# A change to a kernel

A Trainium2 kernel in raw Bass. Each change is traced through the code before it is run; then its result is given, and at the end why.

## The inputs

The reference program's inputs, by name, type and shape:

~~~text
L0_attn_x: float32 [8, 512, 128]
L0_attn_Wq: float32 [128, 128]
L0_attn_bq: float32 [128]
L0_attn_Wk: float32 [128, 8]
L0_attn_bk: float32 [8]
L0_attn_Wv: float32 [128, 8]
L0_attn_bv: float32 [8]
L0_attn_Wo: float32 [128, 128]
L0_attn_bo: float32 [128]
L0_ffn_Wqkv: float32 [6, 128, 3072]
L0_ffn_q_scale: float32 [6, 64]
L0_ffn_k_scale: float32 [6, 64]
L0_ffn_Wo: float32 [6, 1024, 128]
L0_ffn_ln_g: float32 [6, 128]
L0_ffn_ln_b: float32 [6, 128]
L0_ffn_W1: float32 [6, 128, 682]
L0_ffn_b1: float32 [6, 682]
L0_ffn_W2: float32 [6, 341, 128]
L0_ffn_b2: float32 [6, 128]
~~~

## The kernel

This version passes the check below. Parts that the changes do not touch are left out, as marked.

~~~python
from contextlib import ExitStack
import numpy as np
import concourse.bass as bass
from concourse.bass import OrderedEngineSet
from concourse import mybir
from concourse.alu_op_type import AluOpType as ALU
ACT = mybir.ActivationFunctionType
AX = mybir.AxisListType
F32 = mybir.dt.float32
F32R = mybir.dt.float32r
BF16 = mybir.dt.bfloat16
P = 128
B, S, D = 8, 512, 128
TILES = S // P
MQA_H, MQA_D = 16, 8
DEPTH, H, DH = 6, 16, 64
INNER = H * DH
WINDOW = 32
FF = int(D * 4 * 2 / 3)
FC = -(-FF // P)
# ... lines 21 to 26 stand in the diff
L2_EPS2 = 1e-24
class Events:
    def __init__(self, semaphore, per):
        self.sem, self.per = semaphore, per
    def at(self, k, cycle):
        return cycle * self.per + (self.per + k)
def rotary_tables():
    half = np.arange(0, DH, 2, dtype=np.float32)
    inv_freq = (np.float32(1.0) / np.power(np.float32(10000.0), half / np.float32(DH))).astype(np.float32)
    t = np.arange(S, dtype=np.float32)
    freqs = (t[:, None] * inv_freq[None, :]).astype(np.float32)
    base = ((half + np.float32(0.4 * DH)) / np.float32(1.4 * DH)).astype(np.float32)
    power = ((t - S // 2) / np.float32(WINDOW // 2)).astype(np.float32)
    scale = np.power(base[None, :].astype(np.float64), power[:, None].astype(np.float64))
    cos, sin = np.cos(freqs.astype(np.float64)), np.sin(freqs.astype(np.float64))
    both = lambda a, b: np.concatenate([a, b], -1)
    return np.stack([both(cos * scale, cos * scale), both(sin * scale, -sin * scale),
                     both(cos / scale, cos / scale), both(sin / scale, -sin / scale)]).astype(np.float32)
def constants_stage(nc, c, x_in, credits, arrived):
    with ExitStack() as ctx:
        zeroed = ctx.enter_context(nc.semaphore("zeroed"))
        selected = ctx.enter_context(nc.semaphore("selected"))
        loaded = ctx.enter_context(nc.semaphore("loaded"))
        spread = ctx.enter_context(nc.semaphore("spread"))
        block = ctx.enter_context(nc.Block())
        @block.sync
        def _(sp):
            for b in range(B):
                sp.dma_start(c["x_tok"][:, b * TILES:(b + 1) * TILES, :],
# ... lines 56 to 62 stand in the diff
                    sp.dma_start(c[mask][rows, :], c["mask_win"][0:WINDOW, :]).then_inc(spread, 16)
            sp.wait_ge(loaded, 16 * B)
            sp.wait_ge(spread, 16 * 2 * (P // WINDOW - 1))
        @block.vector
        def _(dve):
            nc.vector.memset(arrived["w1"][:, :, :], 0.0)
            nc.vector.memset(arrived["w2"][:, FC - 1, :], 0.0)
            nc.vector.memset(arrived["b1"][:, :, :], 0.0)
            nc.vector.memset(c["ones"][:, :], 1.0)
            nc.vector.memset(c["mean_of"][:, :], 1.0 / D)
            nc.vector.memset(c["minus_half"][:, :], -0.5)
            nc.vector.memset(c["least"][:, 0, :], L2_EPS2 / (QK_SCALE * QK_SCALE))
            nc.vector.memset(c["least"][:, 1, :], L2_EPS2)
# ... lines 76 to 82 stand in the diff
        def _(pool):
            pool.wait_ge(zeroed, 1)
            step = [0]
            def select(out, pattern, compare, base, fill, channel):
                nc.gpsimd.affine_select(out=out, in_=out, compare_op=compare, fill=fill, base=base,
                                        pattern=pattern, channel_multiplier=channel).then_inc(selected, 1)
                step[0] += 1
# ... lines 90 to 97 stand in the diff
                select(own, [[0, 8], [-1, 2 * WINDOW]], ALU.is_ge, WINDOW, MASKED, 1)
            select(c["mask_first"][0:WINDOW, :].rearrange("p (h k) -> p h k", k=2 * WINDOW),
                   [[0, 8], [1, 2 * WINDOW]], ALU.is_ge, -WINDOW, MASKED, 0)
SLOTS = 32
AHEAD = 5
GROUPS = MQA_H * SLOTS // P
PER_GROUP = MQA_H // GROUPS
QKV_W = D + 2 * MQA_D
SCORE_SCALE = float(np.float32(1.0) / np.sqrt(np.float32(MQA_D)))
PROB_AT = {0: 0, 1: 512, 3: 896, 2: 1024}
PROB_BANKS = ((0,), (1, 3), (2,))
PROBS_W = 1280
def mqa_events(sem):
    return {
        **{f"{name}{k}": Events(sem(f"a_{name}{k}"), n) for name, n in (("stats", 2), ("var", 1), ("rstd", 1))
           for k in range(3)},
        "v": Events(sem("a_v"), 1),
        "xn": Events(sem("a_xn"), 1), "xnT_full": Events(sem("a_xnT_full"), 1), "xnT": Events(sem("a_xnT"), 1),
        "qkv_full": Events(sem("a_qkv_full"), 2), "hi": Events(sem("a_hi"), 2), "lo": Events(sem("a_lo"), 2),
        "t1_full": Events(sem("a_t1_full"), 5), "t1": Events(sem("a_t1"), 5),
        "s_full": Events(sem("a_s_full"), MQA_H * TILES), "s_max": Events(sem("a_s_max"), MQA_H * TILES),
# ... lines 119 to 124 stand in the diff
        "attn": Events(sem("a_attn"), GROUPS),
        "oT_full": Events(sem("a_oT_full"), 1), "oT": Events(sem("a_oT"), 1), "proj": Events(sem("a_proj"), 1),
        "o": Events(sem("a_o"), 1), "x2": Events(sem("a_x2"), 1), "y": Events(sem("a_y"), 1),
        "yT_full": Events(sem("a_yT_full"), 1), "yT": Events(sem("a_yT"), 1),
    }
def mqa_stage(nc, c, e, weights, residual, first_layer):
    with ExitStack() as ctx:
        def sb(name, shape, dt=F32):
            return ctx.enter_context(nc.sbuf_tensor(name, shape, dt))
        def bank(name):
            return ctx.enter_context(nc.psum_tensor(name, [P, 512], F32))
        wqkv = sb("a_wqkv", [P, QKV_W])
        bqkv = sb("a_bqkv", [1, QKV_W])
        wo, bo = sb("a_wo", [P, D]), sb("a_bo", [1, D])
        stat6, stat = sb("a_stat6", [P, 3, TILES, 6]), sb("a_stat", [P, 3, TILES, 2])
        var, rstd = sb("a_varb", [P, 3, TILES]), sb("a_rstdb", [P, 3, TILES])
        xn, xnT = sb("a_xnb", [P, TILES, D]), sb("a_xnTb", [P, S])
        qa = sb("a_qa", [P, TILES, MQA_H, SLOTS], F32R)
        ka = sb("a_ka", [P, TILES, PER_GROUP, SLOTS], F32R)
        va = sb("a_va", [P, TILES, SLOTS])
        qT0 = sb("a_qT0", [P, GROUPS, S], F32R)
        qT1 = sb("a_qT1", [P, GROUPS, S], F32R)
        kT = sb("a_kT", [P, PER_GROUP, S], F32R)
        kT1 = sb("a_kT1", [P, PER_GROUP, S], F32R)
        v_next = sb("a_v_next", [P, TILES, MQA_D])
        row_max = sb("a_row_max", [P, TILES, MQA_H])
        probs = sb("a_probs", [P, 2, PER_GROUP, PROBS_W])
        pv = sb("a_pvb", [P, S])
# ... lines 153 to 159 stand in the diff
        pv_bank = bank("a_pv_bank")
# ... lines 161 to 166 stand in the diff
        pvT = turn[1][:, :].rearrange("p (t h s) -> p t h s", t=TILES, h=PER_GROUP)
        def each(eng, sequence, next_sequence=lambda: None):
            sequence(0, first=True)
            next_sequence()
            with eng.Fori(1, B - 1) as b:
                sequence(b)
            next_sequence()
            sequence(B - 1, last=True)
        @block.sync
        def _(sp):
            at = 0
            for w, b_, n in (("Wq", "bq", D), ("Wk", "bk", MQA_D), ("Wv", "bv", MQA_D)):
                sp.dma_start(wqkv[:, at:at + n], weights[w]).then_inc(w_loaded, 16)
                sp.dma_start(bqkv[:, at:at + n], weights[b_].rearrange("(a n) -> a n", a=1)).then_inc(w_loaded, 16)
                at += n
            sp.dma_start(wo[:, :], weights["Wo"]).then_inc(w_loaded, 16)
            sp.dma_start(bo[:, :], weights["bo"].rearrange("(a n) -> a n", a=1)).then_inc(w_loaded, 16)
            sp.wait_ge(w_loaded, 16 * 8)
            first_layer(sp)
            with sp.Fori(0, B) as b:
                sp.wait_ge(w_loaded, 16 * 8)
                sp.wait_ge(e["x2"].sem, e["x2"].at(1, b))
                sp.dma_start(residual[:, bass.ds(b * TILES, TILES), :], x_tok[:, bass.ds(b * TILES, TILES), :])\
                    .then_inc(stored, 16)
            sp.wait_ge(stored, 16 * B)
        @block.gpsimd
        def _(pool):
            nc.gpsimd.memset(va[:, :, :], 0.0)
            nc.gpsimd.memset(qa[:, :, :, :].bitcast(F32), 0.0)
            nc.gpsimd.memset(kT[:, :, :].bitcast(F32), 0.0)
            nc.gpsimd.memset(ka[:, :, :, :].bitcast(F32), 0.0).then_inc(padded, 1)
            pool.wait_ge(padded, 1)
            nc.gpsimd.memset(ka[:, :, :, 24:26].bitcast(F32), 1.0)
            nc.gpsimd.memset(va[:, :, MQA_D:MQA_D + 1], 1.0).then_inc(padded, 1)
            def inverse_deviation(norm, b):
                pool.wait_ge(e[f"var{norm}"].sem, e[f"var{norm}"].at(1, b))
                nc.gpsimd.tensor_tensor(rstd[:, norm, :], var[:, norm, :], c["minus_half"][:, 0:TILES],
                                        ALU.pow).then_inc(e[f"rstd{norm}"].sem, 1)
            def keys_again(b):
                pool.wait_ge(e["t1"].sem, e["t1"].at(1, b))
                pool.wait_ge(e["st_full"].sem, e["st_full"].at(0, b))
                blocks = lambda keys: keys[:, :, :].rearrange("p i (t n) -> p (i t) n", n=P)
# ... lines 209 to 221 stand in the diff
            inverse_deviation(1, B - 1)
            inverse_deviation(2, B - 1)
        @block.tensor
        def _(pe):
            pe.wait_ge(w_loaded, 16 * 8)
            pe.wait_ge(padded, 2)
            def scores(b, g, i, qt):
                s = (g * PER_GROUP + i) * TILES + qt
# ... lines 230 to 238 stand in the diff
                at = 0
# ... lines 240 to 254 stand in the diff
                for i in range(PER_GROUP):
                    last = nc.tensor.matmul(pv_bank[32 * i:32 * i + 32, kt * P:S], va[:, kt, :],
                                            probs[:, g % 2, i, PROB_AT[kt]:PROB_AT[kt] + S - kt * P],
                                            start=(kt == 0), stop=(kt == TILES - 1))
                if kt == TILES - 1:
                    last.then_inc(e["pv_full"].sem, 1)
            def turn_with_max(b, g):
                pe.wait_ge(e["m"].sem, e["m"].at(g + 1, b))
                turned(b, 0, stacked(g), "t2_full", ("t2", g + 1, 0))
            def head(b, shifted=None, for_max=None, weighted=None, between=None):
                for what, k in (("T", 0), ("S", 0), ("T", 1), ("S", 1), ("T", 2), ("S", 2), ("V", 0), ("S", 3)):
                    if what == "T" and shifted:
                        scoresT(b, *shifted, k)
                    elif what == "S" and for_max:
                        scores(*for_max, k)
                    elif what == "V" and weighted:
                        for kt in weighted[1]:
                            weighted_values(b, weighted[0], kt)
                    if (what, k) == ("S", 1) and between:
                        between()
            user = {}
            def free(bank_, b):
                if bank_ in user:
                    name, k, ahead = user[bank_]
                    pe.wait_ge(e[name].sem, e[name].at(k, b + ahead))
            def next_sequence():
                for bank_, (name, k, ahead) in user.items():
                    user[bank_] = (name, k, ahead - 1)
            def turned(b, bank_, sources, full, used):
                free(bank_, b)
                for t, source in enumerate(sources):
                    last = nc.tensor.transpose(turn[bank_][:, t * P:(t + 1) * P], source, ident[:, :])
                last.then_inc(e[full].sem, 1)
                user[bank_] = used
            def turn_values(b, g):
                pe.wait_ge(e["pv"].sem, e["pv"].at(g + 1, b))
                turned(b, 1, [pv[:, t * P:(t + 1) * P] for t in range(TILES)], "pvT_full", ("attn", g + 1, 0))
            def turn_xn(b):
                pe.wait_ge(e["xn"].sem, e["xn"].at(1, b + 1))
                turned(b, 0, [xn[:, t, :] for t in range(TILES)], "xnT_full", ("xnT", 1, 1))
            def project(b, u):
                pe.wait_ge(e["xnT"].sem, e["xnT"].at(1, b + 1))
                free(0, b)
                for t in (2 * u, 2 * u + 1):
                    out = turn[0][:, (t % 2) * QKV_W:(t % 2 + 1) * QKV_W]
                    nc.tensor.matmul(out, xnT[:, t * P:(t + 1) * P], wqkv[:, :], start=True, stop=False)
                    last = nc.tensor.matmul(out, ones[0:1, 0:P], bqkv[0:1, :], start=False, stop=True)
                last.then_inc(e["qkv_full"].sem, 1)
                user[0] = ("lo", u + 1, 1)
            def stacked(g):
                return [qa[:, t, g * PER_GROUP:(g + 1) * PER_GROUP, :].bitcast(F32).rearrange("p r s -> p (r s)")
# ... lines 306 to 312 left out
            def turn_attn(b):
                pe.wait_ge(e["attn"].sem, e["attn"].at(GROUPS, b))
# ... lines 315 to 327 left out
            def sequence(b, first=False, last=False):
                pe.wait_ge(e["k1"].sem, e["k1"].at(1, b))
                pe.wait_ge(e["t1"].sem, e["t1"].at(5, b))
                for g in range(GROUPS):
                    pe.wait_ge(e["t2"].sem, e["t2"].at(g + 1, b))
                    for i in range(PER_GROUP):
                        h = g * PER_GROUP + i
                        then = h + AHEAD
                        head(b, shifted=(g, i), weighted=(g - 1, (i,)) if g else None,
                             for_max=(b, then // PER_GROUP, then % PER_GROUP) if then < MQA_H else None,
                             between=(lambda: turn_with_max(b, g + 1)) if i == 3 and g + 1 < GROUPS else None)
                        if g >= 2 and i == 0:
                            turn_values(b, g - 2)
                        if (g, i) == (1, 1) and not first:
# ... lines 342 to 352 left out
                if last:
                    turn_values(b, GROUPS - 2)
                    head(b, weighted=(GROUPS - 1, range(TILES)))
                    turn_values(b, GROUPS - 1)
# ... lines 357 to 361 left out
                head(b, for_max=(b + 1, 0, 0), weighted=(GROUPS - 1, (0, 1)))
                turn_values(b, GROUPS - 2)
                head(b, for_max=(b + 1, 0, 1), weighted=(GROUPS - 1, (2, 3)), between=lambda: turn_queries(b, 1))
                head(b, for_max=(b + 1, 0, 2), between=lambda: turn_queries(b, 2))
                turn_values(b, GROUPS - 1)
# ... lines 367 to 378 left out
            for g in range(GROUPS):
                turn_queries(-1, g)
            pe.wait_ge(e["t1"].sem, e["t1"].at(3, 0))
            for i in range(PER_GROUP):
# ... lines 383 to 387 left out
        def _(act):
# ... lines 389 to 391 left out
            def exps(b, g, i):
                h = g * PER_GROUP + i
                for n_bank, (at, n) in enumerate(((0, 512), (512, 512), (1024, 256))):
# ... lines 395 to 397 left out
                    nc.scalar.activation(probs[:, g % 2, i, at:at + n], scoreT[n_bank][:, 0:n], ACT.Exp,
                                         scale=SCORE_SCALE).then_inc(e["exp"].sem, 1)
# ... lines 400 to 402 left out
            def hi_parts(b, u):
# ... lines 404 to 407 left out
                k = qkv[:, :, D:D + MQA_D].unsqueeze(2).broadcast_to([P, 2, PER_GROUP, MQA_D])
# ... lines 409 to 413 left out
            def keys_turned(b):
                act.wait_ge(e["t1_full"].sem, e["t1_full"].at(1, b + 1))
                for i in range(PER_GROUP):
                    rows = slice(32 * i, 32 * i + 32)
                    last = copy(kT[rows, i, :], turn[0][rows, :])
                last.then_inc(e["t1"].sem, 1)
            def queries_turned(b, g):
                act.wait_ge(e["t1_full"].sem, e["t1_full"].at(g + 2, b + 1))
                copy(qT0[:, g, :], turn[0][:, :]).then_inc(e["t1"].sem, 1)
# ... lines 423 to 434 left out
            def turned_with_max(b, g):
                act.wait_ge(e["t2_full"].sem, e["t2_full"].at(g + 1, b))
                copy(qT1[:, g, :], turn[0][:, :]).then_inc(e["t2"].sem, 1)
            def sequence(b, first=False, last=False):
                for g in range(GROUPS):
                    for i in range(PER_GROUP):
                        exps(b, g, i)
                        if i == 3 and g + 1 < GROUPS:
# ... lines 443 to 445 left out
                        if (g, i) == (1, 1) and not first:
# ... lines 447 to 457 left out
                if last:
                    values_group(b, GROUPS - 1)
# ... lines 460 to 463 left out
                values_group(b, GROUPS - 1)
# ... lines 465 to 473 left out
            for g in range(GROUPS):
                queries_turned(-1, g)
            values_next(-1)
            turned_with_max(0, 0)
            each(act, sequence)
        @block.vector
        def _(dve):
            dve.wait_ge(padded, 2)
            def mean_and_var(b, norm, tiles, after=None):
                stats = e[f"stats{norm}"]
                dve.wait_ge(padded, 2)
                if after:
                    dve.wait_ge(e[after].sem, e[after].at(1, b))
                for t, tile in enumerate(tiles):
                    last = nc.vector.bn_stats(stat6[:, norm, t, :], tile)
                last.then_inc(stats.sem, 1)
                dve.wait_ge(stats.sem, stats.at(1, b))
                nc.vector.memset(carrier[:, :], 0.0)
                for t in range(TILES):
                    last = nc.vector.bn_aggr(stat[:, norm, t, :], stat6[:, norm, t, :])
                last.then_inc(stats.sem, 1)
                dve.wait_ge(stats.sem, stats.at(2, b))
                nc.vector.tensor_scalar(var[:, norm, :], stat[:, norm, :, 1], LN_EPS, None,
                                        ALU.add).then_inc(e[f"var{norm}"].sem, 1)
            def normalised(b, norm, out, tiles):
                dve.wait_ge(e[f"rstd{norm}"].sem, e[f"rstd{norm}"].at(1, b))
                for t, tile in enumerate(tiles):
                    last = nc.vector.tensor_scalar(out[:, t, :], tile, stat[:, norm, t, 0:1], rstd[:, norm, t:t + 1],
                                                   ALU.subtract, ALU.mult)
                return last
            def weighted(b, g):
                dve.wait_ge(e["pvT_full"].sem, e["pvT_full"].at(g + 1, b))
                nc.vector.reciprocal(recip[:, g, :, :], pvT[:, :, :, MQA_D]).then_inc(e["recip"].sem, 1)
                dve.wait_ge(e["recip"].sem, e["recip"].at(g + 1, b))
                width = PER_GROUP * MQA_D
                nc.vector.tensor_tensor(
                    attn[:, :, g * width:(g + 1) * width].rearrange("p t (h d) -> p t h d", d=MQA_D),
                    pvT[:, :, :, 0:MQA_D], recip[:, g, :, :].unsqueeze(3).broadcast_to([P, TILES, PER_GROUP, MQA_D]),
                    ALU.mult).then_inc(e["attn"].sem, 1)
            def lo_parts(b, u):
                dve.wait_ge(e["hi"].sem, e["hi"].at(u + 1, b + 1))
                qkv = turn[0][:, 0:2 * QKV_W].rearrange("p (t n) -> p t n", t=2)
                two = slice(2 * u, 2 * u + 2)
                q = qkv[:, :, 0:D].rearrange("p t (h d) -> p t h d", d=MQA_D)
                k = qkv[:, :, D:D + MQA_D].unsqueeze(2).broadcast_to([P, 2, PER_GROUP, MQA_D])
                nc.vector.tensor_tensor(qa[:, two, :, 8:16], q, qa[:, two, :, 0:8].bitcast(F32), ALU.subtract)
                nc.vector.memset(qa[:, two, :, 24:26].bitcast(F32), 0.0)
                nc.vector.tensor_tensor(ka[:, two, :, 16:24], k, ka[:, two, :, 0:8].bitcast(F32),
                                        ALU.subtract).then_inc(e["lo"].sem, 1)
            def maxima(b, g, i):
                for qt in range(TILES):
# ... lines 525 to 532 stand in the diff
                dve.wait_ge(e["t1_full"].sem, e["t1_full"].at(g + 2, b))
                nc.vector.tensor_scalar(qa[:, :, heads, 24], row_max[:, :, heads], -1.0, None,
                                        ALU.mult).then_inc(e["m_hi"].sem, 1)
                dve.wait_ge(e["m_hi"].sem, e["m_hi"].at(g + 1, b))
                nc.vector.scalar_tensor_tensor(out=qa[:, :, heads, 25], in0=row_max[:, :, heads], scalar=-1.0,
                                               in1=qa[:, :, heads, 24].bitcast(F32), op0=ALU.mult,
                                               op1=ALU.subtract).then_inc(e["m"].sem, 1)
            def tiles_of(b):
                return [x_tok[:, b * TILES + t, :] for t in range(TILES)]
            projected = [turn[1][:, t * P:(t + 1) * P] for t in range(TILES)]
            def add_output(b):
                dve.wait_ge(e["o"].sem, e["o"].at(1, b))
                four = x_tok[:, bass.ds(b * TILES, TILES), :]
                nc.vector.tensor_tensor(four, four, o[:, :, :], ALU.add).then_inc(e["x2"].sem, 1)
            def sequence(b, first=False, last=False):
                for g in range(GROUPS):
                    for i in range(PER_GROUP):
                        then = g * PER_GROUP + i + AHEAD
                        if then < MQA_H:
                            maxima(b, then // PER_GROUP, then % PER_GROUP)
                        if i == 2 and g + 1 < GROUPS:
                            negated_maxima(b, g + 1)
                        if g >= 2 and i == 1:
                            weighted(b, g - 2)
                        if not first:
                            if (g, i) == (0, 0):
                                mean_and_var(b - 1, 1, projected, "proj")
                            elif (g, i) == (0, 1):
                                normalised(b - 1, 1, o, projected).then_inc(e["o"].sem, 1)
                            elif (g, i) == (0, 2):
                                add_output(b - 1)
                            elif (g, i) == (0, 3):
                                mean_and_var(b - 1, 2, tiles_of(b - 1), "x2")
                            elif (g, i) == (1, 0):
                                normalised(b - 1, 2, y, tiles_of(b - 1)).then_inc(e["y"].sem, 1)
                        if last:
                            continue
                        if (g, i) == (1, 3):
                            mean_and_var(b + 1, 0, tiles_of(b + 1))
                        elif (g, i) == (2, 0):
                            normalised(b + 1, 0, xn, tiles_of(b + 1)).then_inc(e["xn"].sem, 1)
                        elif g == 3 and i < 2:
                            lo_parts(b, i)
                if last:
                    weighted(b, GROUPS - 2)
                    weighted(b, GROUPS - 1)
                    mean_and_var(b, 1, projected, "proj")
                    normalised(b, 1, o, projected).then_inc(e["o"].sem, 1)
# ... lines 581 to 584 left out
                for i in range(PER_GROUP):
                    maxima(b + 1, 0, i)
                    if i == 0:
                        weighted(b, GROUPS - 2)
                    elif i == 2:
                        weighted(b, GROUPS - 1)
# ... lines 591 to 596 left out
            for i in range(PER_GROUP):
# ... lines 598 to 602 left out
PAIRS = H // 2
HALF = PAIRS // 2
KEYS = 2 * WINDOW
# ... lines 606 to 609 left out
CYCLE = {
    "PE": "mean V:0 Pq:3 var Tq:2 O:0 S:1 Tk:2 Pk:3 spread X:1 Pv:3 V:1 Tq:3 Pq:4 GG S:2 Pk:4 Tk:3 W:0 O:1 AA "
    "X:2 Pv:4 V:2 Pq:5 Tq:4 S:3 O:2 W:1 Pk:5 Tk:4 W:2 X:3 Pv:5 A2 V:3 Pq:6 Tq:5 O:3 S:4 W:3 Pk:6 Tk:5 F4 "
    "X:4 Pv:6",
# ... lines 614 to 623 left out
RINGS = {"Tq": 1, "Tk": 1, "X": 1, "V": 1, "O": 1, "W": 1, "mean": 1, "var": 1, "spread": 1, "GG": 2, "AA": 1, "A2": 1,
# ... lines 625 to 632 left out
    found, at = {}, 0
# ... lines 634 to 641 left out
    return next(at for _, n, at in tokens("PE") if n == name and (at - t) % TILES == 0)
def steps_of(engine, kind):
    steps = []
    for token, name, t in tokens(engine):
# ... lines 646 to 654 left out
        if engine == "PE" and name == "W" and t == 0 and kind in ("start", "first"):
# ... lines 656 to 658 left out
        if token == "VM:2" and kind in ("start", "first"):
# ... lines 660 to 662 left out
        if name in ("F4", "XN") and kind in ("start", "first"):
            steps.append((("NF",), 0, ""))
    if kind in ("start", "first") and engine in ("Act", "Pool", "DVE"):
        steps.append((("NF" if engine != "DVE" else "NL",), 0, ""))
    return steps
def layer_events(sem):
    each = lambda *names: {n: Events(sem(n), TILES) for n in names}
    once = lambda *names: {n: Events(sem(n), 1) for n in names}
    return {
        "xs_hi": Events(sem("xs_hi"), 2), "xs": Events(sem("xs"), 2),
        **each(*(f"{w}_{n}" for w in "qk" for n in ("proj", "square", "rotated", "sums", "floor", "norm", "added", "ready",
                                                    "T_full", "T"))),
        **each("v_proj", "v"), **{f"v_moved{m}": Events(sem(f"v_moved{m}"), 160) for m in range(TILES)},
        **each("s_full", "row_max", "shifted", "exp", "pT_full", "pT"),
        "pv_full": Events(sem("pv_full"), 2 * TILES), "recip": Events(sem("recip"), 2 * TILES),
        "attn": Events(sem("attn"), 2 * TILES),
# ... lines 679 to 681 left out
        "gate_full": Events(sem("gate_full"), 2), "gelu": Events(sem("gelu"), FC),
        "up_full": Events(sem("up_full"), 2), "gated": Events(sem("gated"), FC),
# ... lines 684 to 710 left out
def layers_stage(nc, c, e, w, arrived):
    with ExitStack() as ctx:
        def sb(name, shape, dt=F32):
            return ctx.enter_context(nc.sbuf_tensor(name, shape, dt))
        def banks(name):
            return ctx.enter_context(nc.psum_tensor(name, [P, 2 * 512], F32))
        def sem(name):
            return ctx.enter_context(nc.semaphore(name))
# ... lines 719 to 731 left out
        kT = sb("kTb", [P, PAIRS, WINDOW + S])
        v = sb("vb", [P, 2, 2, PAIRS, VW])
        v_win = sb("v_win", [P, 2, WINDOWS, PAIRS, VW])
        row_max = sb("row_maxb", [P, 2, PAIRS])
        probs = sb("probs", [P, PAIRS, 2, KEYS])
# ... lines 737 to 744 left out
        proj, score = banks("proj"), banks("score")
# ... lines 746 to 750 left out
        block = ctx.enter_context(nc.Block())
        ident, ident_bf, ones = c["ident"], c["ident_bf"], c["ones"]
# ... lines 753 to 762 left out
        def run(eng, name, step, next_cycle=lambda: None, new_layer=lambda layer: None):
# ... lines 764 to 772 left out
            with eng.Fori(0, DEPTH - 1) as layer:
# ... lines 774 to 776 left out
                cycle("first", layer * B + B, 0, layer + 1)
# ... lines 778 to 789 left out
        def _(sp):
            def step(s_, t, token, cyc, b, new):
                kind = s_[0]
                if kind == "VM":
                    moved = e[f"v_moved{t % TILES}"].sem
                    wait_tile(sp, "v", t, cyc)
                    sp.sem_inc(sp_ready, 1)
                    wait_tile(sp, "pv_full", t - 2, cyc, 2)
                    sp.sem_inc(sp_ready, 1)
# ... lines 799 to 806 left out
                elif kind == "LO":
                    wait_tile(sp, "w_full", -1, cyc)
                    sp.sem_inc(sp_ready, 1)
                    sp.dma_start(wo[:, :, :], w["Wo"][bass.ds(new, 1)].rearrange("a (c p) n -> p (a c) n", p=P))\
                        .then_inc(wo_loaded, 16)
            def new_layer(layer):
                sp.wait_ge(p_used, layer * 2 + 2)
                sp.sem_inc(sp_ready, 1)
# ... lines 815 to 820 left out
        def _(pool):
# ... lines 822 to 824 left out
            nc.gpsimd.memset(kT[:, :, 0:WINDOW], 0.0)
# ... lines 826 to 830 left out
            def step(s_, t, token, cyc, b, new):
# ... lines 832 to 837 left out
                elif kind in ("Aq", "Ak"):
                    wait_tile(pool, f"{w_}_rotated", t, cyc)
                    nc.gpsimd.tensor_tensor(by_cos[:, j, :], by_cos[:, j, :], by_sin[:, j, :],
                                            ALU.add).then_inc(e[f"{w_}_added"].sem, 1)
# ... lines 842 to 858 left out
        def _(pe):
# ... lines 860 to 874 left out
            def step(s_, t, token, cyc, b, new):
# ... lines 876 to 902 left out
                elif kind == "S":
# ... lines 904 to 907 left out
                    for a in range(2):
                        nc.tensor.matmul(score[:, a * 512:a * 512 + 512], ident_bf[:, :], mask[:, :], start=True, stop=True)
                    for i in range(PAIRS):
                        for n in range(WINDOWS):
                            queries = slice(n * WINDOW, (n + 1) * WINDOW)
                            keys = slice((t % TILES) * P + n * WINDOW, (t % TILES) * P + n * WINDOW + KEYS)
                            for a in range(2):
                                rows = slice(a * DH, (a + 1) * DH)
                                at = a * 512 + i * KEYS
                                last = nc.tensor.matmul(score[queries, at:at + KEYS], qT[rows, t % 2, i, queries],
                                                        kT[rows, i, keys], start=False, stop=True, skip_group_check=True)
                    last.then_inc(e["s_full"].sem, 1)
                elif kind == "X":
                    wait_tile(pe, "exp", t, cyc)
                    out = take(SLOT[token], cyc, "pT", tile_at("pT", t, 1))
                    for i in range(PAIRS):
                        last = nc.tensor.transpose(out[:, i * P:(i + 1) * P], probs[:, i, :, :].rearrange("p a k -> p (a k)"),
                                                   ident[:, :])
                    last.then_inc(e["pT_full"].sem, 1)
                elif kind == "V":
# ... lines 928 to 931 left out
                    pe.sem_inc(ready, 1)
                    for half, out in ((0, score), (1, second)):
# ... lines 934 to 1020 left out
        def _(act):
# ... lines 1022 to 1024 left out
            def step(s_, t, token, cyc, b, new):
# ... lines 1026 to 1047 left out
                elif kind == "EQ":
                    wait_tile(act, "q_T_full", t, cyc)
                    wait_tile(act, "s_full", t - 2, cyc)
                    copy(qT[:, t % 2, :, :], ring[SLOT[f"Tq:{in_cycle('Tq', t)}"]][:, :].rearrange("p (i n) -> p i n", n=P))\
                        .then_inc(e["q_T"].sem, 1)
                elif kind == "EK":
                    wait_tile(act, "k_T_full", t, cyc)
                    wait_tile(act, "s_full", t - 3, cyc)
                    tile = t % TILES
                    copy(kT[:, :, WINDOW + tile * P:WINDOW + (tile + 1) * P],
                         ring[SLOT[f"Tk:{in_cycle('Tk', t)}"]][:, :].rearrange("p (i n) -> p i n", n=P))\
                        .then_inc(e["k_T"].sem, 1)
                elif kind == "EXP":
                    wait_tile(act, "shifted", t, cyc)
                    nc.scalar.activation(probs[:, :, :, :], probs[:, :, :, :], ACT.Exp).then_inc(e["exp"].sem, 1)
                elif kind == "EX":
                    wait_tile(act, "pT_full", t, cyc)
                    wait_tile(act, "pv_full", t - 1, cyc, 2)
                    copy(pT[:, :, :], ring[SLOT[f"X:{in_cycle('X', t)}"]][:, :].rearrange("p (i n) -> p i n", n=P))\
# ... lines 1067 to 1099 left out
        def _(dve):
            dve.wait_ge(padded, 2)
            dve.wait_ge(tables_loaded, 16 * 4)
            def step(s_, t, token, cyc, b, new):
# ... lines 1104 to 1129 left out
                elif kind in ("Rq", "Rk"):
                    wait_tile(dve, f"{w_}_square", t, cyc)
                    wait_tile(dve, f"{w_}_norm", t - 2, cyc)
                    nc.vector.tensor_reduce(sums[:, t % 2, j, :], squares[:, :].rearrange("p (h d) -> p h d", d=DH), AX.X,
                                            ALU.add).then_inc(e[f"{w_}_sums"].sem, 1)
# ... lines 1135 to 1139 left out
                elif kind == "MX":
                    wait_tile(dve, "s_full", t, cyc)
                    nc.vector.tensor_reduce(row_max[:, :, :].rearrange("p a i -> p (a i)"),
                                            score[:, :].rearrange("p (g k) -> p g k", k=KEYS), AX.X,
                                            ALU.max).then_inc(e["row_max"].sem, 1)
                elif kind == "SB":
                    wait_tile(dve, "row_max", t, cyc)
                    wait_tile(dve, "pT_full", t - 1, cyc)
                    nc.vector.tensor_tensor(probs[:, :, :, :].rearrange("p i a k -> p a i k"),
                                            score[:, :].rearrange("p (a i k) -> p a i k", a=2, k=KEYS),
                                            row_max[:, :, :].unsqueeze(3).broadcast_to([P, 2, PAIRS, KEYS]),
                                            ALU.subtract).then_inc(e["shifted"].sem, 1)
                elif kind == "R":
                    for half in range(2):
                        weighted = (score if half == 0 else ring[SLOT[f"V:{in_cycle('V', t)}"]])[:, :]\
# ... lines 1155 to 1164 left out
                elif kind == "WX":
# ... lines 1166 to 1169 left out
                    nc.vector.tensor_tensor(x, ring[SLOT[f"W:{in_cycle('W', t)}"]][:, 0:P], x, ALU.add)\
# ... lines 1171 to 1183 left out
                elif kind == "NF":
# ... lines 1185 to 1187 left out
                    nc.vector.tensor_tensor(b1[:, :], ring[SLOT["F4"]][:, 0:2 * FC],
                                            in_b1[:, :, :].rearrange("p a j -> p (a j)"), ALU.add).then_inc(p_bias, 1)
# ... lines 1190 to 1195 left out
            def ffn(kind, cyc, b):
# ... lines 1197 to 1207 left out
                elif kind == "FV":
                    wait_seq(dve, "var_full", cyc)
                    nc.vector.tensor_scalar(f_var[:, :], ring_of("var")[:, 0:TILES], LN_EPS, None, ALU.add)\
# ... lines 1211 to 1224 left out
                elif kind in ("A01", "A2m"):
                    wait_seq(dve, "up_full", cyc, 1 if kind == "A01" else 2)
                    for k in (0, 1) if kind == "A01" else (2,):
# ... lines 1228 to 1230 left out
                        nc.vector.scalar_tensor_tensor(out=hidden[0:n, k, :], in0=up, scalar=b1[0:n, k:k + 1],
                                                       in1=hidden[0:n, k, :], op0=ALU.add, op1=ALU.mult)\
                            .then_inc(e["gated"].sem, 1)
                elif kind == "XN":
                    wait_seq(dve, "y_full", cyc)
                    x = rows(0, P, S)
                    nc.vector.tensor_tensor(x, ring_of("F4")[:, 0:S], x, ALU.add).then_inc(e["x_new"].sem, 1)
            run(dve, "DVE", step)
def output_stage(nc, c, residual, out_dram):
    with ExitStack() as ctx:
        def sb(name, shape, dt=F32):
            return ctx.enter_context(nc.sbuf_tensor(name, shape, dt))
        def sem(name):
            return ctx.enter_context(nc.semaphore(name))
# ... lines 1245 to 1247 left out
        turn = [ctx.enter_context(nc.psum_tensor(f"o_turn{b}", [P, S], F32)) for b in range(B)]
        turned, stats, var_done, rstd_done = sem("o_turned"), sem("o_stats"), sem("o_vard"), sem("o_rstdd")
        normalised, summed, stored, x_loaded = sem("o_normalised"), sem("o_summed"), sem("o_stored"), sem("o_x_loaded")
        block = ctx.enter_context(nc.Block())
# ... lines 1252 to 1259 left out
        def _(pool):
            pool.wait_ge(x_loaded, 16)
            for b in range(B + 1):
                if b < B:
                    pool.wait_ge(var_done, b + 1)
                    nc.gpsimd.tensor_tensor(rstd[:, b, :], var[:, b, :], c["minus_half"][:, 0:TILES],
                                            ALU.pow).then_inc(rstd_done, 1)
                if b >= 1:
                    pool.wait_ge(normalised, b)
                    four = x[:, (b - 1) * TILES:b * TILES, :]
                    nc.gpsimd.tensor_tensor(four, four, o[:, (b - 1) % 2, :, :], ALU.add).then_inc(summed, 1)
        @block.vector
        def _(dve):
            for b in range(B + 1):
                if b < B:
                    dve.wait_ge(turned, b + 1)
                    for t in range(TILES):
                        last = nc.vector.bn_stats(stat6[:, b % 2, t, :], turn[b][:, t * P:(t + 1) * P])
                    last.then_inc(stats, 1)
                    dve.wait_ge(stats, 2 * b + 1)
                    for t in range(TILES):
                        last = nc.vector.bn_aggr(stat[:, b, t, :], stat6[:, b % 2, t, :])
                    last.then_inc(stats, 1)
                    dve.wait_ge(stats, 2 * b + 2)
                    nc.vector.tensor_scalar(var[:, b, :], stat[:, b, :, 1], LN_EPS, None, ALU.add).then_inc(var_done, 1)
                if b >= 1:
                    dve.wait_ge(rstd_done, b)
                    if b >= 3:
                        dve.wait_ge(summed, b - 2)
                    for t in range(TILES):
                        last = nc.vector.tensor_scalar(o[:, (b - 1) % 2, t, :], turn[b - 1][:, t * P:(t + 1) * P],
                                                       stat[:, b - 1, t, 0:1], rstd[:, b - 1, t:t + 1],
                                                       ALU.subtract, ALU.mult)
                    last.then_inc(normalised, 1)
        @block.sync
        def _(sp):
            sp.dma_start(x[:, :, :], residual).then_inc(x_loaded, 16)
            for b in range(B):
                sp.wait_ge(summed, b + 1)
                sp.dma_start(out_dram[b].rearrange("(t p) d -> p t d", p=P),
                             x[:, b * TILES:(b + 1) * TILES, :]).then_inc(stored, 16)
            sp.wait_ge(stored, 16 * B)
def program(nc, a, out_dram):
    with ExitStack() as ctx:
        def sb(name, shape, dt=F32):
            return ctx.enter_context(nc.sbuf_tensor(name, shape, dt))
        def sem(name):
            return ctx.enter_context(nc.semaphore(name))
        c = {
# ... lines 1309 to 1315 stand in the diff
        arrived = arriving(sb, sem)
        ffn_inputs = {n: a["L0_ffn_" + n] for n in FFN_INPUTS}
        def first_layer(sp):
            for k in range(4):
                sp.dma_start(arrived["tables"][:, k, :, :], a["tables"][k].rearrange("(t p) d -> p t d", p=P))\
                    .then_inc(arrived["tables_loaded"], 16)
            load_layer(sp, arrived, ffn_inputs, 0)
        residual = nc.dram_tensor("residual", (P, B * TILES, D), F32, kind="Internal").ap()
        with nc.sbuf_tensor("x_tok", [P, B * TILES, D], F32) as x_tok:
            c["x_tok"] = x_tok
            constants_stage(nc, c, a["L0_attn_x"], list(mqa.values()) + list(layers.values()), arrived)
            mqa_stage(nc, c, mqa, {n: a["L0_attn_" + n] for n in ("Wq", "bq", "Wk", "bk", "Wv", "bv", "Wo", "bo")},
                      residual, first_layer)
        layers_stage(nc, c, layers, ffn_inputs, arrived)
        output_stage(nc, c, residual, out_dram)
FFN_INPUTS = ("Wqkv", "q_scale", "k_scale", "Wo", "ln_g", "ln_b", "W1", "b1", "W2", "b2")
def kernel(**inputs):
    import concourse.bacc as bacc
    from concourse.bass_utils import run_bass_kernel_spmd
    nc = bacc.Bacc("TRN2", target_bir_lowering=False, num_devices=1)
    arrays = {name: np.ascontiguousarray(a) for name, a in inputs.items()}
    arrays["tables"] = rotary_tables()
    args = {n: nc.dram_tensor(n, a.shape, mybir.dt.from_np(a.dtype), kind="ExternalInput").ap()
            for n, a in arrays.items()}
    out = nc.dram_tensor("out", (B, S, D), F32, kind="ExternalOutput").ap()
    program(nc, args, out)
    return run_bass_kernel_spmd(nc, [arrays], core_ids=[0]).results[0]["out"]
~~~

## The check

Each version is built for the chip and then run in the instruction-level simulator with its race detector on. The run must end, and the outputs must be finite and agree with the reference within bounds. A version can fail by a data race, a semaphore race, a deadlock, NaN or inf, wrong values, a read of memory that it has not written, or a refusal by the build. The simulator fills memory that was never written with NaN and refuses most reads of bytes that still belong to an earlier tile.

## Change 1, to the kernel above

~~~diff
--- before.py
+++ after.py
@@ -21,6 +21,7 @@
 FR = FF - (FC - 1) * P
 BIAS_ROW = 96
 QK_SCALE = 8.0
+LOWEST = float(np.finfo(np.float32).min)
 MASKED = -1e30
 LOWEST = -3e38
 LN_EPS = 1e-5
@@ -56,7 +57,7 @@
                              x_in[b].rearrange("(t p) d -> p t d", p=P)).then_inc(loaded, 16)
             for e in credits:
                 sp.sem_inc(e.sem, e.per)
-            sp.wait_ge(selected, 9)
+            sp.wait_ge(selected, 8)
             for n in range(1, P // WINDOW):
                 rows = slice(n * WINDOW, (n + 1) * WINDOW)
                 for mask in ("mask_win", "mask_first"):
@@ -76,7 +77,6 @@
             nc.vector.memset(c["ident"][:, :], 0.0)
             nc.vector.memset(c["ident_bf"][:, :], 0.0)
             nc.vector.memset(c["mask_qk"][:, :], 0.0)
-            nc.vector.memset(c["mask_kq"][:, :], 0.0)
             nc.vector.memset(c["mask_win"][0:WINDOW, :], 0.0)
             nc.vector.memset(c["mask_first"][0:WINDOW, :], 0.0).then_inc(zeroed, 1)
         @block.gpsimd
@@ -90,8 +90,7 @@
                 pool.wait_ge(selected, step[0])
             select(c["ident"][:, :], [[-1, P]], ALU.not_equal, 0, 1.0, 1)
             select(c["ident_bf"][:, :], [[-1, P]], ALU.not_equal, 0, 1.0, 1)
-            select(c["mask_qk"][:, :], [[-1, P]], ALU.is_ge, 0, MASKED, 1)
-            select(c["mask_kq"][:, :], [[1, P]], ALU.is_ge, 0, MASKED, -1)
+            select(c["mask_qk"][:, S - P:S], [[-1, P]], ALU.is_ge, 0, MASKED, 1)
             for mask in ("mask_win", "mask_first"):
                 own = c[mask][0:WINDOW, :].rearrange("p (h k) -> p h k", k=2 * WINDOW)
                 select(own, [[0, 8], [1, 2 * WINDOW]], ALU.is_ge, 0, MASKED, -1)
@@ -119,6 +118,7 @@
         "m_hi": Events(sem("a_m_hi"), GROUPS), "m": Events(sem("a_m"), GROUPS),
         "t2_full": Events(sem("a_t2_full"), GROUPS), "t2": Events(sem("a_t2"), GROUPS),
         "st_full": Events(sem("a_st_full"), 3 * MQA_H), "exp": Events(sem("a_exp"), 3 * MQA_H),
+        "causal": Events(sem("a_causal"), TILES * GROUPS),
         "pv_full": Events(sem("a_pv_full"), GROUPS), "pv": Events(sem("a_pv"), GROUPS),
         "k1": Events(sem("a_k1"), 1),
         "pvT_full": Events(sem("a_pvT_full"), GROUPS), "recip": Events(sem("a_recip"), GROUPS),
@@ -153,7 +153,7 @@
         recip = sb("a_recipb", [P, GROUPS, TILES, PER_GROUP])
         attn, attnT = sb("a_attnb", [P, TILES, D]), sb("a_attnTb", [P, S])
         o, y = sb("a_ob", [P, TILES, D]), sb("a_yb", [P, TILES, D])
-        carrier = sb("a_carrier", [P, 1])
+        carrier, unused = sb("a_carrier", [P, 1]), sb("a_unused", [P, 2, S], BF16)
         turn = [bank("a_turn0"), bank("a_turn1")]
         score = [bank("a_score0"), bank("a_score1")]
         scoreT = [bank("a_scoreT0"), bank("a_scoreT1"), bank("a_scoreT2")]
@@ -161,6 +161,8 @@
         w_loaded = ctx.enter_context(nc.semaphore("a_w_loaded"))
         padded = ctx.enter_context(nc.semaphore("a_padded"))
         stored = ctx.enter_context(nc.semaphore("a_stored"))
+        pool_ready = ctx.enter_context(nc.semaphore("a_pool_ready"))
+        dve_ready = ctx.enter_context(nc.semaphore("a_dve_ready"))
         block = ctx.enter_context(nc.Block())
         ident, ident_bf, ones = c["ident"], c["ident_bf"], c["ones"]
         x_tok, xT = c["x_tok"], c["xT"]
@@ -209,13 +211,27 @@
                 nc.gpsimd.tensor_tensor(blocks(kT1), blocks(kT).bitcast(F32),
                                         ones[:, :].unsqueeze(1).broadcast_to([P, PER_GROUP * TILES, P]),
                                         ALU.mult).then_inc(e["k1"].sem, 1)
+            def causal(b, g):
+                pool.wait_ge(e["exp"].sem, e["exp"].at(3 * PER_GROUP * (g + 1), b))
+                pool.sem_inc(pool_ready, 1)
+                for kt in range(TILES):
+                    own = probs[:, g % 2, :, PROB_AT[kt]:PROB_AT[kt] + P]
+                    nc.gpsimd.affine_select(out=own, in_=own, compare_op=ALU.is_ge, fill=0.0, base=0,
+                                            pattern=[[0, PER_GROUP], [1, P]], channel_multiplier=-1)\
+                        .then_inc(e["causal"].sem, 1)
             def sequence(b, first=False, last=False):
                 if not first:
                     inverse_deviation(1, b - 1)
+                causal(b, 0)
+                if not first:
                     inverse_deviation(2, b - 1)
+                causal(b, 1)
                 if not last:
                     inverse_deviation(0, b + 1)
+                causal(b, 2)
+                if not last:
                     keys_again(b + 1)
+                causal(b, 3)
             inverse_deviation(0, 0)
             keys_again(0)
             each(pool, sequence)
@@ -230,9 +246,8 @@
                 n = P * (qt + 1)
                 out = score[s % 2]
                 pe.wait_ge(e["s_max"].sem, e["s_max"].at(s - 1, b))
-                nc.tensor.matmul(out[:, 0:n], qT0[:, g, qt * P:(qt + 1) * P], kT[:, i, 0:n], start=True, stop=False)
-                nc.tensor.matmul(out[:, n - P:n], ident_bf[:, :], c["mask_qk"][:, :],
-                                 start=False, stop=True).then_inc(e["s_full"].sem, 1)
+                nc.tensor.matmul(out[:, 0:n], qT0[:, g, qt * P:(qt + 1) * P], kT[:, i, 0:n], start=True,
+                                 stop=True).then_inc(e["s_full"].sem, 1)
             def scoresT(b, g, i, n_bank):
                 h = g * PER_GROUP + i
                 pe.wait_ge(e["exp"].sem, e["exp"].at(3 * h + n_bank - 2, b))
@@ -240,15 +255,13 @@
                 for kt in PROB_BANKS[n_bank]:
                     n = S - kt * P
                     out = scoreT[n_bank]
-                    nc.tensor.matmul(out[:, at:at + n], kT1[:, i, kt * P:(kt + 1) * P], qT1[:, g, kt * P:S],
-                                     start=True, stop=False)
-                    last = nc.tensor.matmul(out[:, at:at + P], ident_bf[:, :], c["mask_kq"][:, :],
-                                            start=False, stop=True)
+                    last = nc.tensor.matmul(out[:, at:at + n], kT1[:, i, kt * P:(kt + 1) * P], qT1[:, g, kt * P:S],
+                                            start=True, stop=True)
                     at += n
                 last.then_inc(e["st_full"].sem, 1)
             def weighted_values(b, g, kt):
+                pe.wait_ge(e["causal"].sem, e["causal"].at(TILES * g + kt + 1, b))
                 if kt == 0:
-                    pe.wait_ge(e["exp"].sem, e["exp"].at(3 * PER_GROUP * (g + 1), b))
                     pe.wait_ge(e["pv"].sem, e["pv"].at(g, b))
                     if g == 0:
                         pe.wait_ge(e["v"].sem, e["v"].at(1, b))
@@ -525,8 +538,12 @@
                     h = g * PER_GROUP + i
                     s = h * TILES + qt
                     dve.wait_ge(e["s_full"].sem, e["s_full"].at(s + 1, b))
-                    nc.vector.tensor_reduce(row_max[:, qt, h:h + 1], score[s % 2][:, 0:P * (qt + 1)], AX.X,
-                                            ALU.max).then_inc(e["s_max"].sem, 1)
+                    dve.wait_ge(e["s_max"].sem, e["s_max"].at(s - 1, b))
+                    dve.sem_inc(dve_ready, 1)
+                    n = P * (qt + 1)
+                    nc.vector.tensor_tensor_reduce(unused[:, s % 2, 0:n], score[s % 2][:, 0:n], c["mask_qk"][:, S - n:S], 1.0,
+                                                   LOWEST, ALU.add, ALU.max, accum_out=row_max[:, qt, h:h + 1])\
+                        .then_inc(e["s_max"].sem, 1)
             def negated_maxima(b, g):
                 heads = slice(g * PER_GROUP, (g + 1) * PER_GROUP)
                 dve.wait_ge(e["s_max"].sem, e["s_max"].at((g + 1) * PER_GROUP * TILES, b))
@@ -1309,7 +1326,7 @@
             "xT": sb("xT", [P, B, S]),
             "ident": sb("ident", [P, P]), "ident_bf": sb("ident_bf", [P, P], BF16),
             "ones": sb("ones", [P, P]), "mean_of": sb("mean_of", [P, P]), "minus_half": sb("minus_half", [P, H]), "least": sb("least", [P, 2, H]),
-            "mask_qk": sb("mask_qk", [P, P], BF16), "mask_kq": sb("mask_kq", [P, P], BF16),
+            "mask_qk": sb("mask_qk", [P, S], BF16),
             "mask_win": sb("mask_win", [P, 512], BF16), "mask_first": sb("mask_first", [P, 512], BF16),
         }
         mqa, layers = mqa_events(sem), layer_events(sem)
~~~

### Trace

1. Hunks in order.
 - Constant: `LOWEST = float(np.finfo(np.float32).min)` is added above the existing `LOWEST = -3e38`.
 - Constants stage: the `selected` threshold goes from 9 to 8; the `mask_kq` memset and select go; the `mask_qk` select covers only columns `S - P:S`.
 - Events: new `causal`, per 16.
 - Buffers and semaphores: `unused` [P,2,512] BF16, `a_pool_ready`, `a_dve_ready`.
 - Pool: `causal(b, g)`, interleaved into `sequence`.
 - PE: mask matmuls removed from `scores` and `scoresT`; `weighted_values` waits on `causal` in place of `exp`.
 - DVE: `tensor_tensor_reduce` with the mask, in place of `tensor_reduce`.
 - Allocation: `mask_qk` becomes [P,512] BF16; `mask_kq` goes.

2. `LOWEST`: the later assignment wins, so -3e38 is the seed. It is finite and below MASKED -1e30.

3. Select count: `ident`, `ident_bf` and `mask_qk` make 3. The mask loop makes 2 masks × 2 = 4, and the final `mask_first` makes 1, for 8 in all. `sp.wait_ge(selected, 8)` matches.

4. Mask contents: the memset covers `mask_qk[:, :]`, all 512 columns, before `zeroed`. The select then puts MASKED where p - k < 0 in 384:512. A row tile qt reads `c["mask_qk"][:, S - n:S]` with n = 128(qt+1). At qt=0 this is 384:512, exactly the triangle; at qt=3 it is 0:512, with 384 zeros and then the triangle. In each case the triangle lands on the diagonal block. No printed line still uses `mask_kq`.

5. Is the new DVE operand set legal? in0 is PSUM fp32, in1 is SBUF bf16, out is SBUF bf16 and the accumulator output goes to SBUF fp32. The Trainium skill's PSUM page allows at most one tensor input from PSUM, and there is one. The two-quadrant hang needs two SBUF tensor inputs, and there is one. The reduction result `row_max` is F32; only the discarded elementwise result is bf16. The argument order 1.0, LOWEST, add, max reads as scale, seed, op0, op1. The builder's own check of it is not printed, so a small risk stays.

6. Does `unused` race with itself? Slot s%2 was last written at s-2. The wait `e["s_max"].at(s - 1, b)` counts s-1 completions in the batch, which are indices 0 to s-2. At b=0, s=0 it needs 64-1=63 and the credit is 64. At s=1 it needs 64. At s=63 it needs 126, met by indices 0..61. At the next batch s=0 it needs 127, so index 62 is done, and that index used slot 0. The waited increments are earlier on DVE itself, so there is no cycle. Beyond SP's credit, all `s_max` increments come from one strict FIFO engine.

7. PSUM score banks: PE writes `score[s % 2]` after `s_max` at(s-1), so the reader at s-2 has finished. The single matmul has `start=True, stop=True` and writes 0:n, exactly the range DVE reads. `s_full` moves to that matmul, still one increment per s.

8. `scoresT`: bank 1 takes kt=1 in columns 0:384 and kt=3 in 384:512, both starting. The second start clears the first one's written-bits but not its data, and nothing accumulates afterwards. `last` is the final matmul, so `st_full` still counts 3 per head.

9. Do unmasked future keys spoil the exponential? The shift is the causal maximum, so a future key may give exp above 1. With `SCORE_SCALE` = 1/√8, overflow needs a raw score about 250 above the maximum. Layer-normalised queries and keys of width 8 make that unlikely for ordinary weights, though the weight values are not printed. The block is then filled with 0.0 rather than multiplied.

10. The Pool select: partition is key p, free is query q; pattern `[[0, PER_GROUP], [1, P]]` with multiplier -1 keeps q - p ≥ 0, the same predicate as the old `mask_kq`. The own blocks start at 0, 512, 1024 and 896, each holding queries kt*P to kt*P+127. Later columns are all past the key and need no mask. The operand is fp32 SBUF, shape [128,4,128], in place, so Pool never touches PSUM.

11. Does PE read probs ordered? For g=0, kt=0, b=0 PE waits 16+1 and for kt=3 it waits 16+4. For g=3, kt=3 it waits 16(b+1)+16. Pool waited `exp` at 12(g+1) before these selects, so Act's writes are covered through Pool. kt=1 reads 512:896 while the select for kt=3 writes 896:1024; the ranges are disjoint. The GPSIMD page warns that consecutive Pool instructions do not synchronise cores, but each completion needs all eight cores, and a core takes them in turn, so the counts are ordered. The selects do not depend on each other.

12. Reuse of probs: Act's guard for group g stands in left-out lines. The existing PE reader signals release only through `pv_full`, after kt=3. PE now waits on all four selects before that, so any release by `pv_full` also covers Pool.

13. Can Pool's new order deadlock? A middle batch:
 - `inverse_deviation(1, b-1)` needs DVE at (0,0), which waits on `proj`. PE's head (0,1) needs DVE beyond that for `s_max`, so `proj` is issued before any V of batch b.
 - `causal(b,0)` needs 12 exps, hence PE through T2 of (0,3). DVE must pass (0,1), whose `rstd1` Pool has already made, and (0,2), whose negated maxima feed `turn_with_max`. None needs `rstd2`.
 - `inverse_deviation(2, b-1)` needs var2 from DVE (0,3). It precedes `causal(b,1)`, and DVE needs `rstd2` at (1,0). PE's V at (1,0) needs only `causal(b,0)`.
 - `causal(b,1)` needs group 1's exps. DVE reaches (1,3) for var0, Pool makes `rstd0`, and DVE uses it at (2,0). PE's V at (2,0) needs `causal(b,1)`, already in front.
 - `causal(b,2)` follows, and frees V in group 3.

14. Suspicion: does `keys_again(b + 1)`, placed before `causal(b, 3)`, need something that waits on `causal(b,3)`? It waits `st_full` at(0,b+1), all 48 of batch b. Those end in PE's g=3 loop, whose V's use group 2. It also waits `t1` at(1,b+1), the key copy. PE's first V of group 3 stands in `head(b, for_max=(b + 1, 0, 0), weighted=(GROUPS - 1, (0, 1)))`, where S:0 precedes V and already needs the new kT. The key turn is therefore issued earlier. On Act the copy must likewise precede `values_group(b, GROUPS - 1)`, because PE had to pass S:0 before producing that `pv_full`. No cycle. `k1` for b+1 then comes before the next sequence asks for it.

15. Ends: the first batch skips the two b-1 deviations. The last skips `rstd0` and the keys, does `causal(b,3)`, and PE's final head takes all four kt. Both then finish through `inverse_deviation(1, B - 1)` and (2, B - 1).

16. `pool_ready` and `dve_ready` only rise and are never waited on, so no wait can be met wrongly. `causal` gets its 16 credits through `list(mqa.values())`. Space grows by 2 KiB plus 512 bytes per partition, which is small.

17. Weighing: no fault is established. The riskiest access is Pool's in-place rewrite of `probs` between Act and PE, closed by `pe.wait_ge(e["causal"].sem, e["causal"].at(TILES * g + kt + 1, b))` and Pool's `exp` wait. What remains is a builder objection to `tensor_tensor_reduce`, or a left-out line that moves a wait. The forecast is a pass.

Verdict before the run: it passes the check (chance of passing: 80 in 100).

### Result

The version passed the check. It also gave the right result on a Trainium2 chip.

## Why change 1 passed

A near version failed with a data race:

~~~text
RaceCondition: Single-core race (core 0)
WRITE(a_unused) without proper synchronization with prior op WRITE(a_unused) which is DVE instruction #34, but this WRITE is only synchronized with DVE instructions through #33.
Prior Instruction I-2712 : DVE TENSOR_TENSOR_REDUCE_ADD_MAX out=[dt.bfloat16@a_unused_set:[[512, 128], [1, 128]], dt.float32@a_row_max_set:[[64, 128], [1, 1]]] in=[dt.float32@a_score0_set:[[512, 128], [1, 128]], dt.bfloat16@mask_qk_set+384:[[512, 128], [1, 128]], -300000000000000000000000000000000000000, 1] isa_opcode=174 verify=True op_name=TENSOR_TENSOR_REDUCE_ADD_MAX rd1_en=True subdim=0 shape=CustomDveShape.TTSS imm2=0.0 row=1 perf_max=0 stateful=False 
[cut]
~~~

From that version to this one:

~~~diff
--- before.py
+++ after.py
@@ -154,5 +154,5 @@
         attn, attnT = sb("a_attnb", [P, TILES, D]), sb("a_attnTb", [P, S])
         o, y = sb("a_ob", [P, TILES, D]), sb("a_yb", [P, TILES, D])
-        carrier, unused = sb("a_carrier", [P, 1]), sb("a_unused", [P, S], BF16)
+        carrier, unused = sb("a_carrier", [P, 1]), sb("a_unused", [P, 2, S], BF16)
         turn = [bank("a_turn0"), bank("a_turn1")]
         score = [bank("a_score0"), bank("a_score1")]
@@ -539,7 +539,8 @@
                     s = h * TILES + qt
                     dve.wait_ge(e["s_full"].sem, e["s_full"].at(s + 1, b))
+                    dve.wait_ge(e["s_max"].sem, e["s_max"].at(s - 1, b))
                     dve.sem_inc(dve_ready, 1)
                     n = P * (qt + 1)
-                    nc.vector.tensor_tensor_reduce(unused[:, 0:n], score[s % 2][:, 0:n], c["mask_qk"][:, S - n:S], 1.0,
+                    nc.vector.tensor_tensor_reduce(unused[:, s % 2, 0:n], score[s % 2][:, 0:n], c["mask_qk"][:, S - n:S], 1.0,
                                                    LOWEST, ALU.add, ALU.max, accum_out=row_max[:, qt, h:h + 1])\
                         .then_inc(e["s_max"].sem, 1)
~~~

The place most easily broken is the discarded elementwise result of `nc.vector.tensor_tensor_reduce`. Every call writes it, and consecutive calls on one DVE queue are not ordered by queue position. The message supplies that rule: the write counts as synchronised only "through #33" while the prior writer is "#34".

In the near version all calls write `unused[:, 0:n]`. The prior instruction reads `a_score0`, takes the mask at 384 for 128 columns and writes `a_row_max` at offset 0, so it is s=0. The unnamed second write is likely s=1, which no wait separates from it.

Here `unused[:, s % 2, 0:n]` puts s=1 in the other slot. Slot reuse lies two calls apart, and `dve.wait_ge(e["s_max"].sem, e["s_max"].at(s - 1, b))` covers it: at b=0, s=2 it needs 65, the credit of 64 plus the increment of s=0. The `s_full` wait implies the same bound, because PE's `scores` waits for `s_max` at s-1 first. So the second slot is the essential edit and the added wait states the ordering directly. Two slots without that wait were not run.

The other new shared access, Pool's rewrite of `probs`, is ordered by the `exp` wait before it and the `causal` wait after it.

The trace in hindsight. The forecast was right. Step 6 decided it: it asked whether `unused` races with itself and closed it on slots s%2 and the wait. Recounted, its values 63, 64, 126 and 127 hold. One phrase of the trace is false: step 9 calls the queries and keys layer-normalised, but `project` multiplies the normalised `xn` by `wqkv` and adds `bqkv`, and no printed line normalises the result.

Step 9 rested on a guess about the weights, step 12 on Act's unprinted guard. Steps 13 and 14 inferred parts of the order from unprinted PE and Act lines. Step 5 read the argument order from the names; the near version's message (ADD_MAX, -3e38, 1) agrees. The pass settles the builder's acceptance, the absence of deadlock and the finite outputs for the inputs tested. Step 17 ranked the `probs` rewrite as riskiest, while the near version failed at `a_unused`.

To carry over. When a DVE reduction is replaced by one that also writes a discarded elementwise output, check that output as a shared buffer: consecutive calls need separate slots, or a wait on the earlier call's completion or an explicit drain. Count how many calls back the existing waits reach before choosing the number of slots.
